# A change to a kernel

A Trainium2 kernel in raw Bass. Each change is traced through the code before it is run; then its result is given, and at the end why.

## The inputs

From the reference program:

~~~python
kernel_name = 'mk_xattn_seq_d2_seqx_r8_d2d27d'
~~~

The reference program's inputs, by name, type and shape:

~~~text
x: float32 [4, 256, 256]
ctx_2048: float32 [4, 512, 256]
mask_BxS2_bf1: bool [4, 512]
L0_xattn_ln1_w: float32 [256]
L0_xattn_ln1_b: float32 [256]
L0_xattn_q_w: float32 [256, 256]
L0_xattn_q_b: float32 [256]
L0_xattn_k_w: float32 [256, 256]
L0_xattn_k_b: float32 [256]
L0_xattn_v_w: float32 [256, 256]
L0_xattn_v_b: float32 [256]
L0_xattn_cproj_w: float32 [256, 256]
L0_xattn_cproj_b: float32 [256]
L0_xattn_ln2_w: float32 [256]
L0_xattn_ln2_b: float32 [256]
L0_xattn_fc_w: float32 [256, 1024]
L0_xattn_fc_b: float32 [1024]
L0_xattn_proj_w: float32 [1024, 256]
L0_xattn_proj_b: float32 [256]
L1_xattn_w_q: float32 [256, 256]
L1_xattn_w_k: float32 [256, 256]
L1_xattn_w_v: float32 [256, 256]
L1_xattn_w_o: float32 [256, 256]
L1_xattn_alpha: float32 []
~~~

## The kernel

This version passes the check below. Parts that the changes do not touch are left out, as marked.

~~~python
# ... lines 1 to 4 stand in the diff
F32R = mybir.dt.float32r
BF16 = mybir.dt.bfloat16
U8 = mybir.dt.uint8
ACT = mybir.ActivationFunctionType
ALU = mybir.AluOpType
AX = mybir.AxisListType
P = 128
B, LQ, D = 4, 256, 256
LK = 512
H, HD = 16, 16
INNER = 4 * D
EPS = 1e-5
GELU_SCALE = (2.0 / 3.141592653589793) ** 0.5
GELU_CUBIC = 0.044715
DC = D // P
TQ = LQ // P
TK = LK // P
FC = INNER // P
GH = 4
NG = H // GH
HC = P // HD
SLOTS = 8
# ... lines 27 to 30 left out
ROW_MAX = ROW_MASK + 1
ROWS = ROW_MAX + 3 * GH
# ... lines 33 to 35 left out
NS = NG * SLOTS
START = 7
U_CT, U_ZT, U_Q, U_K, U_V, PRE_USES = 0, 2, 3, 4, 6, 8
LN1_AT = 7
PRE_AT = {7: U_CT, 8: U_CT + 1, 9: U_ZT, 11: U_Q, 14: U_K, 22: U_K + 1}
V_AT = {36: 0, 38: 1}
POST_AT = {7: "OT", 8: "NT", 9: "CP", 11: "ZT", 13: "F0", 15: "F1", 16: "F2", 19: "F3", 20: "PJ0",
# ... lines 43 to 51 stand in the diff
GELU_CUBE, GELU_TANH, GELU_Y, GELU_SPLIT = 1, 2, 3, 4
LOAD_AT, STORE_AT = 8, 38
# ... lines 54 to 56 left out
(W_OT, W_NT, W_CP, W_ZT, W_F, W_PJ, W_CT, W_HT, W_G, W_S, W_PT, W_PC, W_DL) = 0, 2, 3, 4, 5, 9, 10, 12, 13, 14, 16, 18, 19
# ... lines 58 to 70 stand in the diff
        def sb(name, shape, dt=F32):
            return stack.enter_context(nc.sbuf_tensor(name, shape, dt))
        def ps(name, shape):
            return stack.enter_context(nc.psum_tensor(name, shape, F32))
        def sem(name):
            return stack.enter_context(nc.semaphore(name))
        ident = sb("ident", [P, P])
        ident_b = sb("ident_b", [P, P], BF16)
        sel_small = sb("sel_small", [3 * GH, GH])
        def pair(name, shape):
            return sb(name + "_h", shape, F32R), sb(name + "_l", shape, F32R)
# ... lines 82 to 84 left out
        wc = pair("wc", [P, DC, D])
        wf = pair("wf", [P, DC, INNER])
        wp = pair("wp", [P, FC, D])
        wa = pair("wa", [P, DC, D])
        wo = pair("wo", [P, DC, D])
# ... lines 90 to 95 left out
        cb = sb("cb", [P, D])
        pb = sb("pb", [P, D])
        alpha_c = sb("alpha_c", [P, 1])
        xz = sb("xz", [P, TQ, D])
        minus_half = sb("minus_half", [P, TQ])
# ... lines 101 to 107 stand in the diff
        qf = sb("qf", [P, DC, LQ])
# ... lines 109 to 121 stand in the diff
        with nc.sbuf_tensor("raw_late", [P, 5 * DC * D + 2 * FC * D], F32) as raw_late:
# ... lines 123 to 128 left out
        with nc.sbuf_tensor("ft2", [P, 2, 2 * LQ], F32) as ft2:
            pass
        pc = pair("pc", [P, TK, D])
        pT = pair("pT", [P, DC, LK])
        h = sb("h", [P, TQ, D])
        ln2 = sb("ln2", [P, TQ, 9])
        z2 = sb("z2", [P, TQ, D])
        pcx = sb("pcx", [P, TK, D])
        aT = pair("aT", [P, DC, LQ])
        rden = sb("rden", [P, TQ, H])
        fx2 = sb("fx2", [P, 2, 2 * LQ])
        stat1 = sb("stat1", [P, 4, TQ])
        sel = fx2[0:3 * GH].rearrange("p a n -> p (a n)").bitcast(BF16).rearrange("p (h n) -> p h n", h=GH)
# ... lines 142 to 150 stand in the diff
        om = ps("om", [P, 512])
        pre_ps = ps("pre_ps", [P, 512])
        post_ps = ps("post_ps", [P, 2, 512])
        om_rows = om[:, LQ:LQ + LQ // 2].bitcast(BF16)
        vec_in, bias_in, bc_in = sem("vec_in"), sem("bias_in"), sem("bc_in")
        wq_in, wk_in, wv_in, wc_in = sem("wq_in"), sem("wk_in"), sem("wv_in"), sem("wc_in")
        l1_in, wf_in, wp_in = sem("l1_in"), sem("wf_in"), sem("wp_in")
        x_in, mask_in, cx_in = sem("x_in"), sem("mask_in"), sem("cx_in")
        h_in, pcx_in, h_free = sem("h_in"), sem("pcx_in"), sem("h_free")
        last_h_in, last_cx_in = sem("last_h_in"), sem("last_cx_in")
        sel_in = sem("sel_in")
        pool_step = sem("pool_step")
        consts = sem("consts")
        dve_const = sem("dve_const")
        vec_ps, vec_done = sem("vec_ps"), sem("vec_done")
        bq_ps, bq_done, prep_ps, prep_done = sem("bq_ps"), sem("bq_done"), sem("prep_ps"), sem("prep_done")
# ... lines 167 to 173 stand in the diff
        kh_done, kr_done, km_done, k_parts = (
            sem("kh_done"), sem("kr_done"), sem("km_done"), sem("k_parts"))
        stacked = [sem("stacked0"), sem("stacked1")]
        s1_full, s1_free = sem("s1_full"), sem("s1_free")
# ... lines 178 to 191 stand in the diff
        def await_alone(eng, s, n):
            await_(eng, s, n)
            if not isinstance(n, int):
                eng.nop(nofuse=True)
# ... lines 196 to 202 stand in the diff
            return pre_ps[:]
# ... lines 204 to 213 stand in the diff
            return ap.rearrange("p (c d h) -> p c d h", c=DC, h=HC)
        def chunk(i):
            return slice(i * P, (i + 1) * P)
# ... lines 217 to 228 left out
        def residual(b):
            return xz if is_last(b) else h
        def context(b):
            return cx if is_last(b) else pcx
        def probs1(b):
            return context(b)[:].rearrange("p (t k) d -> p t (k d)", t=TQ)
# ... lines 235 to 238 left out
        def steps_at(b):
            return LAST_AT if is_last(b) else LATE_AT if isinstance(b, int) and b == B - 2 else POST_AT
        def pre_at(b):
            return EARLY_AT if isinstance(b, int) and b == 1 else PRE_AT
        def is_f(b, at):
            return steps_at(b).get(at, "")[:1] == "F"
        def chunk_of(b, at):
            return int(steps_at(b)[at][1])
# ... lines 247 to 321 left out
        def _(pe):
# ... lines 323 to 328 left out
            def products(terms, w, v, n, fresh, whole, start=True, stop=True):
                early, late = (((0, 0), (0, 1)), (1, 0)) if fresh is w else (((0, 0), (1, 0)), (0, 1))
                for i, (o, wi, vi) in enumerate(terms):
                    for k in range(n):
                        for a, c in early:
                            pe.matmul(o, wi(w[a], k), vi(v[c], k), start=start and i == k == a == c == 0, stop=False)
                whole()
                for i, (o, wi, vi) in enumerate(terms):
                    for k in range(n):
                        mm = pe.matmul(o, wi(w[late[0]], k), vi(v[late[1]], k), start=False,
                                       stop=stop and i == len(terms) - 1 and k == n - 1)
                return mm
# ... lines 341 to 390 left out
            def pv(b, g, k):
                if k == 0:
                    await_(pe, s2_free, NS * b + SLOTS * (g + 1))
                    pe.wait_ge(pre_free, PRE_USES * (b + 1))
                for j in range(GH):
                    mm = pe.matmul(om[32 * j:32 * j + VW, 0:LQ], vals[:, k, g * GH + j, :], probs[:, g % 2, j, k, :],
                                   start=k == 0, stop=k == TK - 1)
# ... lines 398 to 414 stand in the diff
                    o = open_(W_CT + c)
                    for k in range(TK):
                        mm = pe.transpose(o[:, chunk(k)], context(b)[:, k, chunk(c)], ident[:])
                    fill(mm, W_CT + c)
                elif step == "OT":
                    pe.wait_ge(o_done, NG * (b + 1))
# ... lines 421 to 436 stand in the diff
                    for c in range(DC):
                        for t in range(TQ):
# ... lines 439 to 445 stand in the diff
                                   for t in range(TQ)], act, w, DC, act, lambda: ready(src))
                    fill(mm, n)
                elif step[0] == "F":
                    i = int(step[1])
# ... lines 450 to 477 stand in the diff
                    i = int(step[2])
                    ready(W_S)
                    ready(W_S + 1)
                    o = open_(W_PT + i)
                    for j in range(2):
                        for t in range(TQ):
                            mm = pe.transpose(o[:, j * LQ + t * P:j * LQ + (t + 1) * P],
# ... lines 485 to 495 stand in the diff
                    pe.wait_ge(l1_in, 16 * 4)
# ... lines 497 to 577 left out
            def iteration(b, first, last):
                for at, ab, g, s, attends in slots(b, last):
# ... lines 580 to 591 left out
                    elif s == 0:
# ... lines 593 to 600 stand in the diff
            def pre(b, n):
# ... lines 602 to 604 left out
                if n < U_Q:
                    dst = zT[0][:].rearrange("p c n -> p (c n)") if n == U_ZT else cT[0][:, n - U_CT, :]
                    act.activation(dst, pre_bank(b, n), ACT.Copy).then_inc(pre_hi, 1)
# ... lines 608 to 631 left out
            def rows(b, g):
                act.wait_ge(rows_ps, NG * b + g + 1)
                act.activation(q_stack[ROW_MASK:ROWS, g * GH:(g + 1) * GH, :],
                               om_rows[ROW_MASK:ROWS, :].unsqueeze(1).to_broadcast([ROWS - ROW_MASK, GH, LQ]),
                               ACT.Copy).then_inc(rows_in, 1)
            def exp(b, g, s):
                if s == 0:
                    await_(act, pv_done, NG * b + g - 1)
                act.wait_ge(s2_full, NS * b + SLOTS * g + s + 1)
                k = 2 * (s % 2)
                act.activation(probs[:, g % 2, s // 2, k:k + 2, :],
# ... lines 643 to 691 stand in the diff
                if at in steps_at(b):
# ... lines 693 to 699 stand in the diff
                if steps_at(b).get(at - 1) in ("S0", "S1"):
                    exp1(b, int(steps_at(b)[at - 1][1]))
# ... lines 702 to 708 left out
            def load_post(b):
                act.wait_ge(h_free, 16 * (b + 1))
                act.dma_start(h[:], x[b].rearrange("(p t) d -> p t d", t=TQ)).then_inc(h_in, 16)
# ... lines 712 to 718 stand in the diff
                    act.wait_ge(prep_ps, 1)
                    act.activation(wa[0][:].rearrange("p c n -> p (c n)"), post_ps[:, 0, :], ACT.Copy, scale=L1_SCALE)\
                       .then_inc(w_hi, 1)
                elif step == "WO":
                    act.wait_ge(prep_ps, 4)
                    act.activation(wo[0][:].rearrange("p c n -> p (c n)"), post_ps[:, 0, :], ACT.Copy).then_inc(w_hi, 1)
# ... lines 725 to 772 left out
            def iteration(b, first, last):
                for at, ab, g, s, attends in slots(b, last):
# ... lines 775 to 788 left out
                    if not last:
# ... lines 790 to 802 stand in the diff
            def norm_stats(src, st, step, b):
                for t in range(TQ):
                    i = dve.bn_stats(st[:, t, 0:6], src[:, t, :])
                i.then_inc(step, 1)
                await_alone(dve, step, 3 * b + 1)
                for t in range(TQ):
                    i = dve.bn_aggr(st[:, t, 6:8], st[:, t, 0:6])
                i.then_inc(step, 1)
                dve.wait_ge(step, 3 * b + 2)
                dve.tensor_scalar(st[:, :, 8], st[:, :, 7], EPS, None, ALU.add).then_inc(step, 1)
            def norm_apply(src, st, z, rstd, b, done):
                dve.wait_ge(rstd, b + 1)
                for t in range(TQ):
                    i = dve.tensor_scalar(z[:, t, :], src[:, t, :], st[:, t, 6:7], st[:, t, 8:9], ALU.subtract, ALU.mult)
                i.then_inc(done, 1)
# ... lines 818 to 842 left out
            def split_max(b, g):
# ... lines 844 to 846 left out
                dve.wait_ge(s1_free, NS * b + SLOTS * (g + 1))
                await_(dve, rows_ps, NG * b + g)
                dve.tensor_copy(part[0], neg).then_inc(max_step, 1)
                dve.wait_ge(max_step, step + 1)
                dve.tensor_tensor(max_rest[:], neg, part[0], ALU.subtract).then_inc(max_step, 1)
                dve.wait_ge(max_step, step + 2)
                dve.tensor_copy(part[1], max_rest[:]).then_inc(max_step, 1)
# ... lines 854 to 898 stand in the diff
                elif step == "PC":
                    low(mixT[1], mixT[0], W_PC)
# ... lines 901 to 928 stand in the diff
            def prepare(step):
# ... lines 930 to 1009 left out
            def post_slot(b, at):
                if is_f(b, at - GELU_Y):
                    gelu_y(b, chunk_of(b, at - GELU_Y))
# ... lines 1013 to 1019 stand in the diff
            def pre_slot(b, at):
# ... lines 1021 to 1029 left out
            def iteration(b, first, last):
                for at, ab, g, s, attends in slots(b, last):
# ... lines 1032 to 1037 left out
                    if attends:
                        attend(ab, g, s)
# ... lines 1040 to 1050 stand in the diff
            def rstd(st, step, b, done):
                pool.wait_ge(step, 3 * b + 3)
                pool.tensor_tensor(st[:, :, 8], st[:, :, 8], minus_half[:], ALU.pow).then_inc(done, 1)
# ... lines 1054 to 1070 left out
            def pre_slot(b, at):
                before = pre_at(b).get(at - 1, 0)
# ... lines 1073 to 1078 left out
                if pre_at(b).get(at - 3) == U_Q:
                    query_low(b)
# ... lines 1081 to 1113 stand in the diff
                pool.wait_ge(pool_step, 2)
                pool.affine_select(out=ident[:], in_=ident[:], compare_op=ALU.not_equal, fill=1.0, base=0,
                                   pattern=[[-1, P]], channel_multiplier=1).then_inc(pool_step, 1)
                pool.affine_select(out=sel_small[:], in_=sel_small[:], compare_op=ALU.is_ge, fill=0.0, base=0,
                                   pattern=[[-3, GH]], channel_multiplier=1).then_inc(pool_step, 1)
# ... lines 1119 to 1133 left out
            def iteration(b, first, last):
                for at in range(START, START + NS):
                    if not last and at == LN1_AT:
                        rstd(ln1, ln1_step, b + 1, rstd1)
                    if not first:
                        post_slot(b - 1, at)
# ... lines 1140 to 1146 stand in the diff
        "L0_xattn_k_w", "L0_xattn_k_b", "L0_xattn_v_w", "L0_xattn_v_b", "L0_xattn_cproj_w", "L0_xattn_cproj_b",
# ... lines 1148 to 1168 left out
~~~

## The check

Each version is built for the chip and then run in the instruction-level simulator with its race detector on. The run must end, and the outputs must be finite and agree with the reference within bounds. A version can fail by a data race, a semaphore race, a deadlock, NaN or inf, wrong values, a read of memory that it has not written, or a refusal by the build. The simulator fills memory that was never written with NaN and refuses most reads of bytes that still belong to an earlier tile.

## Change 1, to the kernel above

~~~diff
--- before.py
+++ after.py
@@ -1,4 +1,5 @@
 from contextlib import ExitStack
+from dataclasses import dataclass
 import concourse.bass as bass
 from concourse import mybir
 F32 = mybir.dt.float32
@@ -43,9 +44,9 @@
            21: "PJ1", 22: "CT0", 23: "PJ2", 24: "CT1", 25: "PJ3", 26: "CX", 27: "HT", 28: "G", 30: "S0",
            31: "S1", 33: "PT0", 34: "PT1", 36: "PC", 37: "DL"}
 EARLY_AT = {7: U_CT, 8: U_CT + 1, 9: U_ZT, 10: U_Q, 14: U_K, 22: U_K + 1}
-LATE_AT = {7: "OT", 8: "NT", 9: "CP", 12: "ZT", 13: "F0", 15: "F1", 16: "F2", 18: "PJ0", 19: "F3",
-           21: "PJ1", 22: "CT0", 23: "PJ2", 24: "CT1", 25: "PJ3", 26: "CX", 27: "HT", 28: "G", 29: "S0",
-           31: "S1", 33: "PT0", 34: "PT1", 36: "PC", 37: "DL"}
+LATE_AT = {19: "OT", 20: "NT", 21: "CP", 23: "ZT", 24: "F0", 26: "F1", 27: "F2", 29: "PJ0", 30: "F3",
+           31: "PJ1", 32: "CT0", 34: "PJ2", 36: "CT1", 37: "PJ3", 38: "CX", 42: "HT", 43: "G", 44: "S0",
+           45: "S1", 50: "PT0", 51: "PT1", 54: "PC", 57: "DL"}
 PREP_AT = {8: "WA", 10: "WT", 12: "CB", 13: "WO", 14: "WC", 16: "WF0", 18: "WF1", 24: "WP0", 26: "WP1",
            38: "END"}
 PREP_LOW_AT = {11: "WT", 12: "WA", 13: "CB", 14: "WO", 15: "WC", 22: "WF0", 23: "WF1", 28: "WP1", 30: "WP0"}
@@ -58,13 +59,56 @@
 POST_BANK = (0, 1, 0, 1, 0, 1, 0, 1, 0, 1, 0, 0, 0, 1, 0, 1, 0, 1, 0, 1)
 LAST_ORDER = [W_OT, W_OT + 1, W_NT, W_CP, W_CT, W_CT + 1, W_ZT, W_F, W_F + 1, W_F + 2, W_F + 3, W_PJ,
               W_HT, W_G, W_S, W_S + 1, W_PT, W_PT + 1, W_PC, W_DL]
-LAST_AT = {7: "OT", 8: "NT", 9: "CP", 10: "CT0", 11: "CT1", 12: "ZT", 14: "F0", 15: "F1", 16: "F2",
-           18: "F3", 19: "PJ0", 20: "PJ1", 21: "PJ2", 22: "PJ3", 23: "CX", 24: "HT", 25: "G", 26: "S0",
+LAST_BANKS = 5
+LAST_AT = {7: "OT", 9: "NT", 10: "CP", 11: "CT0", 12: "CT1", 13: "ZT", 14: "F0", 15: "F1", 16: "F2",
+           17: "F3", 19: "PJ0", 20: "PJ1", 21: "PJ2", 22: "PJ3", 23: "CX", 24: "HT", 25: "G", 26: "S0",
            27: "S1", 29: "PT0", 30: "PT1", 31: "PC", 32: "DL"}
 POST_SPLITS = [W_NT, W_ZT, W_CT, W_CT + 1, W_HT, W_G, W_PT, W_PT + 1, W_PC]
 PRE_SPLITS = [U_CT, U_CT + 1, U_ZT]
 V_LN1W, V_LN1B, V_VB, V_LN2W, V_LN2B, V_FCB, VECS = 0, 2, 4, 6, 8, 10, 18
 STACK_DMAS = 2 * len(TERMS_Q) + 1
+SLOTS_LEFT = 64
+@dataclass
+class Chain:
+    first: int
+    banks: list
+    token: int
+    oT: object
+    aT: tuple
+    z2: object
+    y: tuple
+    pc: tuple
+    pT: tuple
+    fx: list
+    ft: list
+    rden: object
+    ln2: object
+    stat1: object
+    full: list
+    free: list
+    hi: object
+    cx_high: object
+    cx_split: object
+    xb_done: object
+    rden_done: object
+    ln2_step: object
+    rstd2: object
+    z2_done: object
+    hb_done: object
+    square: object
+    cube: object
+    tanh_done: object
+    y_done: object
+    y_hi: object
+    y_split: object
+    max1: object
+    d_step: object
+    def p1T(self):
+        return [t[:, 0:TK, :] for t in self.y]
+    def mixT(self):
+        return [t[:, TK:TK + DC, :] for t in self.y]
+    def gT(self):
+        return [t[:, TK + DC:TK + 2 * DC, :] for t in self.y]
 def build(nc, x, ctx, mask, ln1_w, ln1_b, q_w, q_b, k_w, k_b, v_w, v_b, cproj_w, cproj_b, ln2_w, ln2_b,
           fc_w, fc_b, proj_w, proj_b, l1_q, l1_k, l1_v, l1_o, alpha, out):
     with ExitStack() as stack:
@@ -101,7 +145,10 @@
         ln1 = sb("ln1", [P, TQ, 9])
         cx = sb("cx", [P, TK, D])
         zT = pair("zT", [P, DC, LQ])
-        cT = pair("cT", [P, DC, LK])
+        with nc.sbuf_tensor("cT_h", [P, DC, LK], F32R) as cT_h:
+            pass
+        oT_z = sb("oT_z", [P, NG, LQ])
+        cT = cT_h, sb("cT_l", [P, DC, LK], F32R)
         mask_u = sb("mask_u", [P, LK], U8)
         mask_f = sb("mask_f", [P, LK])
         mask_row = sb("mask_row", [1, LK], BF16)
@@ -109,13 +156,26 @@
         qp = sb("qp", [P, 3, DC, LQ], BF16)
         kf = sb("kf", [P, LK])
         kp = sb("kp", [P, 3, DC, LK], BF16)
-        q_stack = sb("q_stack", [ROWS, H, LQ], BF16)
-        k_stack = sb("k_stack", [ROWS, H, LK], BF16)
+        with nc.sbuf_tensor("q_stack", [ROWS, H, LQ], BF16) as q_stack, \
+                nc.sbuf_tensor("k_stack", [ROWS, H, LK], BF16) as k_stack:
+            pass
+        ft_z = sb("ft_z", [P, 4, 2 * LQ])
+        fx_z = sb("fx_z", [P, 4, 2 * LQ])
+        aT_z = pair("aT_z", [P, DC, LQ])
+        z2_z = sb("z2_z", [P, TQ, D])
+        rden_z = sb("rden_z", [P, TQ, H])
+        ln2_z = sb("ln2_z", [P, TQ, 9])
+        stat1_z = sb("stat1_z", [P, 4, TQ])
+        sb("stack_rest", [P, 456])
         vals = sb("vals", [P, TK, H, VW])
         neg_max = sb("neg_max", [P, 2, TQ, GH])
         max_rest = sb("max_rest", [P, TQ, GH])
         max_cols = sb("max_cols", [P, TQ, ROWS], BF16)
-        probs = sb("probs", [P, 2, GH, TK, LQ])
+        with nc.sbuf_tensor("probs", [P, 2, GH, TK, LQ], F32) as probs:
+            pass
+        pT_z = pair("pT_z", [P, DC, LK])
+        pc_z = pair("pc_z", [P, TK, D])
+        y_z = pair("y_z", [P, FC, LQ])
         oT = sb("oT", [P, NG, LQ])
         qk_rows = oT[0:1, 0:2, :]
         qk_perm = oT[0:1, 2:4, :]
@@ -142,9 +202,6 @@
         fx = [fx2[:, 0, :], fx2[:, 1, :], z2[:].rearrange("p c n -> p (c n)")]
         ft = [ft2[:, 0, :], ft2[:, 1, :],
               qf[:].rearrange("p c n -> p (c n)")]
-        p1T = [t[:, 0:TK, :] for t in y]
-        mixT = [t[:, TK:TK + DC, :] for t in y]
-        gT = [t[:, TK + DC:TK + 2 * DC, :] for t in y]
         raw_q, raw_k, raw_v = [probs[:, 1, 0, 0:2, :], probs[:, 1, 0, 2:4, :], probs[:, 1, 1, 0:2, :]]
         s1 = ps("s1", [P, 2, 512])
         s2 = ps("s2", [P, 2, 512])
@@ -167,7 +224,7 @@
         w_hi, w_lo = sem("w_hi"), sem("w_lo")
         prep_step, sel_done = sem("prep_step"), sem("sel_done")
         ln1_step, z1_done = sem("ln1_step"), sem("z1_done")
-        rstd1, rstd2 = sem("rstd1"), sem("rstd2")
+        rstd1 = sem("rstd1")
         pre_full, pre_free, pre_hi = sem("pre_full"), sem("pre_free"), sem("pre_hi")
         mask_done, row_done = sem("mask_done"), sem("row_done")
         qr_done, qm_done, q_parts = sem("qr_done"), sem("qm_done"), sem("q_parts")
@@ -178,14 +235,18 @@
         s2_full, s2_free = sem("s2_full"), sem("s2_free")
         max_step, max_split, rows_ps, rows_in = sem("max_step"), sem("max_split"), sem("rows_ps"), sem("rows_in")
         pv_done, o_done = sem("pv_done"), sem("o_done")
-        post_full = [sem("post_full0"), sem("post_full1")]
         post_free = [sem("post_free0"), sem("post_free1")]
-        post_hi = sem("post_hi")
-        cx_high, cx_split, xb_done, rden_done = sem("cx_high"), sem("cx_split"), sem("xb_done"), sem("rden_done")
-        h1_done, ln2_step, z2_done, hb_done = sem("h1_done"), sem("ln2_step"), sem("z2_done"), sem("hb_done")
-        square, cube, tanh_done = sem("square"), sem("cube"), sem("tanh_done")
-        y_done, y_hi, y_split = sem("y_done"), sem("y_hi"), sem("y_split")
-        max1, d_step = sem("max1"), sem("d_step")
+        def chain_sems(z):
+            return [sem(n + z) for n in ("post_hi", "cx_high", "cx_split", "xb_done", "rden_done", "ln2_step", "rstd2",
+                                         "z2_done", "hb_done", "square", "cube", "tanh_done", "y_done", "y_hi", "y_split",
+                                         "max1", "d_step")]
+        main = Chain(0, [post_ps[:, 0, :], post_ps[:, 1, :]], 1, oT, aT, z2, y, pc, pT, fx, ft, rden, ln2, stat1,
+                     [sem("post_full0"), sem("post_full1")], post_free, *chain_sems(""))
+        tail = Chain(B - 1, [s1[:, 0, :], s1[:, 1, :], s2[:, 0, :], s2[:, 1, :], pre_ps[:]], 0, oT_z, aT_z, z2_z, y_z, pc_z, pT_z,
+                     [fx_z[:, i, :] for i in range(4)], [ft_z[:, i, :] for i in range(4)], rden_z, ln2_z, stat1_z,
+                     [sem(f"tail_full{i}") for i in range(LAST_BANKS)], [sem(f"tail_free{i}") for i in range(LAST_BANKS)], *chain_sems("_z"))
+        def chain(b):
+            return tail if is_last(b) else main
         def await_(eng, s, n):
             if not isinstance(n, int) or n > 0:
                 eng.wait_ge(s, n)
@@ -196,7 +257,7 @@
         def is_last(b):
             return isinstance(b, int) and b == B - 1
         def bank_of(b, n):
-            return POST_BANK[n] if not is_last(b) else LAST_ORDER.index(n) % 2
+            return POST_BANK[n] if not is_last(b) else LAST_ORDER.index(n) % LAST_BANKS
         def pre_bank(b, n):
             if isinstance(b, int) and b == 0:
                 return (pre_ps[:], post_ps[:, 0, :], post_ps[:, 1, :])[n % 3]
@@ -204,10 +265,11 @@
         def post_use(b, n):
             bank = bank_of(b, n)
             before = POST_BANK[:n] if not is_last(b) else [bank_of(b, m) for m in LAST_ORDER[:LAST_ORDER.index(n)]]
-            return bank, POST_BANK.count(bank) * b + before.count(bank) + 1
+            whole = POST_BANK.count(bank) if not is_last(b) else 0
+            return bank, whole * (b - chain(b).first) + before.count(bank) + 1
         def split_count(b, n):
             splits = POST_SPLITS if not is_last(b) else [m for m in LAST_ORDER if m in POST_SPLITS]
-            return len(POST_SPLITS) * b + splits.index(n) + 1
+            return len(POST_SPLITS) * (b - chain(b).first) + splits.index(n) + 1
         def by_head(ap):
             return ap.rearrange("p (c h d) -> p c d h", c=DC, h=HC)
         def parts_of(ap):
@@ -398,17 +460,18 @@
                 if k == TK - 1:
                     mm.then_inc(pv_done, 1)
             def post(b, step):
+                ch, bi = chain(b), b - chain(b).first
                 def open_(n):
                     bank, count = post_use(b, n)
-                    await_(pe, post_free[bank], count)
-                    return post_ps[:, bank, :]
+                    await_(pe, ch.free[bank], count - 1 + ch.token)
+                    return ch.banks[bank]
                 def ready(n):
                     bank, count = post_use(b, n)
-                    pe.wait_ge(post_free[bank], count + 1)
+                    pe.wait_ge(ch.free[bank], count + ch.token)
                 def ready_high(n):
-                    pe.wait_ge(post_hi, split_count(b, n))
+                    pe.wait_ge(ch.hi, split_count(b, n))
                 def fill(mm, n):
-                    mm.then_inc(post_full[bank_of(b, n)], 1)
+                    mm.then_inc(ch.full[bank_of(b, n)], 1)
                 if step in ("CT0", "CT1"):
                     c = int(step[2])
                     wait_context(pe, b)
@@ -421,16 +484,16 @@
                     for t in range(TQ):
                         o = open_(W_OT + t)
                         for g in range(NG):
-                            mm = pe.transpose(o[:, chunk(g)], oT[:, g, chunk(t)], ident[:])
+                            mm = pe.transpose(o[:, chunk(g)], ch.oT[:, g, chunk(t)], ident[:])
                         fill(mm, W_OT + t)
                 elif step in ("NT", "ZT", "HT"):
                     n = {"NT": W_NT, "ZT": W_ZT, "HT": W_HT}[step]
-                    src = {"NT": z2, "ZT": z2, "HT": residual(b)}[step]
+                    src = {"NT": ch.z2, "ZT": ch.z2, "HT": residual(b)}[step]
                     if step == "NT":
                         ready(W_OT)
                         ready(W_OT + 1)
                     elif step == "ZT":
-                        pe.wait_ge(z2_done, b + 1)
+                        pe.wait_ge(ch.z2_done, bi + 1)
                     else:
                         ready(W_PJ)
                     o = open_(n)
@@ -439,7 +502,7 @@
                             mm = pe.transpose(o[:, c * LQ + t * P:c * LQ + (t + 1) * P], src[:, t, chunk(c)], ident[:])
                     fill(mm, n)
                 elif step in ("CP", "DL"):
-                    n, act, w, src = (W_CP, aT, wc, W_NT) if step == "CP" else (W_DL, mixT, wo, W_PC)
+                    n, act, w, src = (W_CP, ch.aT, wc, W_NT) if step == "CP" else (W_DL, ch.mixT(), wo, W_PC)
                     ready_high(src)
                     o = open_(n)
                     mm = products([(o[:, t * D:(t + 1) * D], lambda v, k, t=t: v[:, k, chunk(t)], lambda v, k: v[:, k, :])
@@ -450,28 +513,29 @@
                     ready_high(W_ZT)
                     o = open_(W_F + i)
                     mm = products([(o[:, j * LQ:(j + 1) * LQ], lambda w, k, f=2 * i + j: w[:, k, chunk(f)],
-                                    lambda v, k: v[:, k, :]) for j in range(2)], wf, aT, DC, aT, lambda: ready(W_ZT))
+                                    lambda v, k: v[:, k, :]) for j in range(2)], wf, ch.aT, DC, ch.aT, lambda: ready(W_ZT))
                     fill(mm, W_F + i)
                 elif step[:2] == "PJ":
                     i = int(step[2])
-                    pe.wait_ge(y_hi, 4 * b + i + 1)
-                    o = open_(W_PJ) if i == 0 else post_ps[:, bank_of(b, W_PJ), :]
+                    pe.wait_ge(ch.y_hi, 4 * bi + i + 1)
+                    o = open_(W_PJ) if i == 0 else ch.banks[bank_of(b, W_PJ)]
                     mm = products([(o[:, t * D:(t + 1) * D], lambda v, k, t=t: v[:, k + 2 * i, chunk(t)],
-                                    lambda v, k: v[:, k + 2 * i, :]) for t in range(TQ)], y, wp, 2, y,
-                                  lambda: pe.wait_ge(y_split, 4 * b + i + 1), start=i == 0, stop=i == 3)
+                                    lambda v, k: v[:, k + 2 * i, :]) for t in range(TQ)], ch.y, wp, 2, ch.y,
+                                  lambda: pe.wait_ge(ch.y_split, 4 * bi + i + 1), start=i == 0, stop=i == 3)
                     if i == 3:
                         fill(mm, W_PJ)
                 elif step == "G":
                     ready_high(W_HT)
                     o = open_(W_G)
                     mm = products([(o[:, c * LQ:(c + 1) * LQ], lambda w, k, c=c: w[:, k, chunk(c)], lambda v, k: v[:, k, :])
-                                   for c in range(DC)], wa, aT, DC, aT, lambda: ready(W_HT))
+                                   for c in range(DC)], wa, ch.aT, DC, ch.aT, lambda: ready(W_HT))
                     fill(mm, W_G)
                 elif step in ("S0", "S1"):
                     t = int(step[1])
                     ready_high(W_G)
                     o = open_(W_S + t)
-                    mm = products([(o, lambda v, k: v[:, k, chunk(t)], lambda v, k: v[:, k, :])], gT, pT, DC, gT,
+                    gT = ch.gT()
+                    mm = products([(o, lambda v, k: v[:, k, chunk(t)], lambda v, k: v[:, k, :])], gT, ch.pT, DC, gT,
                                   lambda: ready(W_G))
                     fill(mm, W_S + t)
                 elif step in ("PT0", "PT1"):
@@ -485,11 +549,11 @@
                                               probs1(b)[:, t, chunk(2 * i + j)], ident[:])
                     fill(mm, W_PT + i)
                 elif step == "PC":
-                    pe.wait_ge(cx_split, b + 1)
+                    pe.wait_ge(ch.cx_split, bi + 1)
                     o = open_(W_PC)
                     ready_high(W_PT + 1)
                     mm = products([(o[:, c * LQ:(c + 1) * LQ], lambda v, k, c=c: v[:, k, chunk(c)], lambda v, k: v[:, k, :])
-                                   for c in range(DC)], pc, p1T, TK, p1T, lambda: ready(W_PT + 1))
+                                   for c in range(DC)], ch.pc, ch.p1T(), TK, ch.p1T(), lambda: ready(W_PT + 1))
                     fill(mm, W_PC)
             def prepare(step):
                 if step == "WA":
@@ -593,8 +657,11 @@
                         for k in range(TK):
                             pv(b, NG - 1, k)
             def epilogue():
-                for step in LAST_AT.values():
-                    post(B - 1, step)
+                for at in range(START, START + SLOTS_LEFT):
+                    if at + NS in steps_at(B - 2):
+                        post(B - 2, steps_at(B - 2)[at + NS])
+                    if at in steps_at(B - 1):
+                        post(B - 1, steps_at(B - 1)[at])
             run(pe, iteration, prologue, epilogue)
         @block.scalar
         def _(act):
@@ -643,49 +710,53 @@
                                s2[:, s % 2, :].rearrange("p (k n) -> p k n", k=2), ACT.Exp).then_inc(s2_free, 1)
             def o_out(b, g):
                 act.wait_ge(pv_done, NG * b + g + 1)
-                act.activation(oT[:, g, :], om[:, 0:LQ], ACT.Copy).then_inc(o_done, 1)
+                act.activation(chain(b).oT[:, g, :], om[:, 0:LQ], ACT.Copy).then_inc(o_done, 1)
             def post(b, step):
+                ch, bi = chain(b), b - chain(b).first
                 def full(n):
                     bank, count = post_use(b, n)
-                    act.wait_ge(post_full[bank], count)
-                    return post_ps[:, bank, :]
+                    act.wait_ge(ch.full[bank], count)
+                    return ch.banks[bank]
                 def high(dst, n):
-                    act.activation(dst.rearrange("p c n -> p (c n)"), full(n), ACT.Copy).then_inc(post_hi, 1)
+                    act.activation(dst.rearrange("p c n -> p (c n)"), full(n), ACT.Copy).then_inc(ch.hi, 1)
                 if step in ("CT0", "CT1"):
                     c = int(step[2])
-                    act.activation(pT[0][:, c, :], full(W_CT + c), ACT.Copy).then_inc(post_hi, 1)
+                    act.activation(ch.pT[0][:, c, :], full(W_CT + c), ACT.Copy).then_inc(ch.hi, 1)
                 elif step in ("NT", "ZT", "HT"):
-                    high(aT[0][:], {"NT": W_NT, "ZT": W_ZT, "HT": W_HT}[step])
+                    high(ch.aT[0][:], {"NT": W_NT, "ZT": W_ZT, "HT": W_HT}[step])
                 elif step[0] == "F":
                     i = int(step[1])
                     ps_ = full(W_F + i)
-                    if i == 3:
-                        act.wait_ge(y_split, 4 * b + 1)
+                    if i >= len(ch.fx):
+                        act.wait_ge(ch.y_split, 4 * bi + i - len(ch.fx) + 1)
                     for j in range(2):
-                        a = act.activation(fx[i % 3][:, j * LQ:(j + 1) * LQ], ps_[:, j * LQ:(j + 1) * LQ], ACT.Identity,
+                        a = act.activation(ch.fx[i % len(ch.fx)][:, j * LQ:(j + 1) * LQ], ps_[:, j * LQ:(j + 1) * LQ], ACT.Identity,
                                            bias=bf[:, 2 * i + j:2 * i + j + 1])
-                    a.then_inc(post_free[bank_of(b, W_F + i)], 1)
+                    a.then_inc(ch.free[bank_of(b, W_F + i)], 1)
                 elif step == "G":
-                    high(gT[0], W_G)
+                    high(ch.gT()[0], W_G)
                 elif step in ("PT0", "PT1"):
                     i = int(step[2])
-                    high(p1T[0][:, 2 * i:2 * i + 2, :], W_PT + i)
+                    high(ch.p1T()[0][:, 2 * i:2 * i + 2, :], W_PT + i)
                 elif step == "PC":
-                    high(mixT[0], W_PC)
+                    high(ch.mixT()[0], W_PC)
             def exp1(b, t):
+                ch, bi = chain(b), b - chain(b).first
                 bank, count = post_use(b, W_S + t)
-                act.wait_ge(post_full[bank], count)
-                act.wait_ge(max1, 2 * b + t + 1)
-                act.wait_ge(cx_split, b + 1)
-                act.activation(probs1(b)[:, t, :], post_ps[:, bank, :], ACT.Exp, bias=stat1[:, 0, t:t + 1],
-                               accum_out=stat1[:, 1, t:t + 1]).then_inc(post_free[bank], 1)
+                act.wait_ge(ch.full[bank], count)
+                act.wait_ge(ch.max1, 2 * bi + t + 1)
+                act.wait_ge(ch.cx_split, bi + 1)
+                act.activation(probs1(b)[:, t, :], ch.banks[bank], ACT.Exp, bias=ch.stat1[:, 0, t:t + 1],
+                               accum_out=ch.stat1[:, 1, t:t + 1]).then_inc(ch.free[bank], 1)
             def gelu_tanh(b, i):
-                act.wait_ge(cube, 4 * b + i + 1)
-                act.activation(ft[i % 3], ft[i % 3], ACT.Tanh, scale=GELU_SCALE * GELU_CUBIC).then_inc(tanh_done, 1)
+                ch, bi = chain(b), b - chain(b).first
+                act.wait_ge(ch.cube, 4 * bi + i + 1)
+                act.activation(ch.ft[i % len(ch.ft)], ch.ft[i % len(ch.ft)], ACT.Tanh, scale=GELU_SCALE * GELU_CUBIC).then_inc(ch.tanh_done, 1)
             def gelu_high(b, i):
-                act.wait_ge(y_done, 4 * b + i + 1)
-                act.activation(y[0][:, 2 * i:2 * i + 2, :].rearrange("p c n -> p (c n)"), fx[i % 3], ACT.Copy)\
-                   .then_inc(y_hi, 1)
+                ch, bi = chain(b), b - chain(b).first
+                act.wait_ge(ch.y_done, 4 * bi + i + 1)
+                act.activation(ch.y[0][:, 2 * i:2 * i + 2, :].rearrange("p c n -> p (c n)"), ch.fx[i % len(ch.fx)], ACT.Copy)\
+                   .then_inc(ch.y_hi, 1)
             def post_slot(b, at):
                 if is_f(b, at - GELU_SPLIT):
                     gelu_high(b, chunk_of(b, at - GELU_SPLIT))
@@ -693,7 +764,7 @@
                     post(b, steps_at(b)[at])
                 if steps_at(b).get(at) == "CX":
                     wait_context(act, b)
-                    act.activation(pc[0][:], context(b)[:], ACT.Copy).then_inc(cx_high, 1)
+                    act.activation(chain(b).pc[0][:], context(b)[:], ACT.Copy).then_inc(chain(b).cx_high, 1)
                 if is_f(b, at - GELU_TANH):
                     gelu_tanh(b, chunk_of(b, at - GELU_TANH))
             def post_slot_end(b, at):
@@ -712,7 +783,7 @@
                 act.dma_start(pcx[:], ctx[b].rearrange("(p k) d -> p k d", k=TK)).then_inc(pcx_in, 16)
             def store(b):
                 bank, count = post_use(b, W_DL)
-                act.wait_ge(post_free[bank], count + 1)
+                act.wait_ge(chain(b).free[bank], count + chain(b).token)
                 act.dma_start(out[b].rearrange("(p t) d -> p t d", t=TQ), residual(b)[:]).then_inc(h_free, 16)
             def prepare(step):
                 if step == "WA":
@@ -790,13 +861,15 @@
                         pre_slot_end(b + 1, at)
                     if not first:
                         post_slot_end(b - 1, at)
-                    if not first and at == STORE_AT:
+                    if not first and not last and at == STORE_AT:
                         store(b - 1)
             def epilogue():
-                for at in range(START, START + NS):
-                    post_slot(B - 1, at)
-                    post_slot_end(B - 1, at)
-                store(B - 1)
+                for at in range(START, START + SLOTS_LEFT):
+                    for b, a in ((B - 2, at + NS), (B - 1, at)):
+                        post_slot(b, a)
+                        post_slot_end(b, a)
+                        if steps_at(b).get(a - 1) == "DL":
+                            store(b)
             run(act, iteration, prologue, epilogue)
         @block.vector
         def _(dve):
@@ -854,45 +927,48 @@
                 dve.wait_ge(max_step, step + 3)
                 dve.tensor_tensor(part[2], max_rest[:], part[1], ALU.subtract).then_inc(max_split, 1)
             def post(b, step):
+                ch, bi = chain(b), b - chain(b).first
+                aT, z2, rden, stat1 = ch.aT, ch.z2, ch.rden, ch.stat1
+                gT, p1T, mixT = ch.gT(), ch.p1T(), ch.mixT()
                 def full(n):
                     bank, count = post_use(b, n)
-                    dve.wait_ge(post_full[bank], count)
-                    return post_ps[:, bank, :]
+                    dve.wait_ge(ch.full[bank], count)
+                    return ch.banks[bank]
                 def low(dst, hi, n):
-                    dve.wait_ge(post_hi, split_count(b, n))
-                    dve.tensor_tensor(dst, post_ps[:, bank_of(b, n), :].rearrange("p (c n) -> p c n", c=dst.shape[1]),
-                                      hi.bitcast(F32), ALU.subtract).then_inc(post_free[bank_of(b, n)], 1)
+                    dve.wait_ge(ch.hi, split_count(b, n))
+                    dve.tensor_tensor(dst, ch.banks[bank_of(b, n)].rearrange("p (c n) -> p c n", c=dst.shape[1]),
+                                      hi.bitcast(F32), ALU.subtract).then_inc(ch.free[bank_of(b, n)], 1)
                 if step in ("CT0", "CT1"):
                     c = int(step[2])
-                    low(pT[1][:, c:c + 1, :], pT[0][:, c:c + 1, :], W_CT + c)
+                    low(ch.pT[1][:, c:c + 1, :], ch.pT[0][:, c:c + 1, :], W_CT + c)
                 elif step == "OT":
                     for t in range(TQ):
                         o = full(W_OT + t).rearrange("p (h e) -> p h e", h=H)
-                        dve.reciprocal(rden[:, t, :], o[:, :, HD]).then_inc(rden_done, 1)
-                        dve.wait_ge(rden_done, 2 * b + t + 1)
+                        dve.reciprocal(rden[:, t, :], o[:, :, HD]).then_inc(ch.rden_done, 1)
+                        dve.wait_ge(ch.rden_done, 2 * bi + t + 1)
                         dve.tensor_tensor(z2[:, t, :].rearrange("p (h d) -> p h d", h=H), o[:, :, 0:HD],
                                           rden[:, t, :].unsqueeze(2).to_broadcast([P, H, HD]), ALU.mult)\
-                           .then_inc(post_free[bank_of(b, W_OT + t)], 1)
+                           .then_inc(ch.free[bank_of(b, W_OT + t)], 1)
                 elif step in ("NT", "ZT", "HT"):
                     low(aT[1][:], aT[0][:], {"NT": W_NT, "ZT": W_ZT, "HT": W_HT}[step])
                 elif step == "CP":
                     o = full(W_CP)
-                    dve.wait_ge(xb_done, b + 1)
+                    dve.wait_ge(ch.xb_done, bi + 1)
                     dve.tensor_tensor(residual(b)[:].rearrange("p t n -> p (t n)"), o, residual(b)[:].rearrange("p t n -> p (t n)"), ALU.add)\
-                       .then_inc(post_free[bank_of(b, W_CP)], 1)
+                       .then_inc(ch.free[bank_of(b, W_CP)], 1)
                     bank, count = post_use(b, W_CP)
-                    dve.wait_ge(post_free[bank], count + 1)
-                    norm_stats(residual(b), ln2, ln2_step, b)
+                    dve.wait_ge(ch.free[bank], count + ch.token)
+                    norm_stats(residual(b), ch.ln2, ch.ln2_step, bi)
                 elif step == "PJ3":
                     o = full(W_PJ)
-                    dve.wait_ge(hb_done, b + 1)
+                    dve.wait_ge(ch.hb_done, bi + 1)
                     dve.tensor_tensor(residual(b)[:].rearrange("p t n -> p (t n)"), o, residual(b)[:].rearrange("p t n -> p (t n)"), ALU.add)\
-                       .then_inc(post_free[bank_of(b, W_PJ)], 1)
+                       .then_inc(ch.free[bank_of(b, W_PJ)], 1)
                 elif step == "G":
                     low(gT[1], gT[0], W_G)
                 elif step in ("S0", "S1"):
                     t = int(step[1])
-                    dve.tensor_reduce(stat1[:, 0, t:t + 1], full(W_S + t), AX.X, ALU.max, negate=True).then_inc(max1, 1)
+                    dve.tensor_reduce(stat1[:, 0, t:t + 1], full(W_S + t), AX.X, ALU.max, negate=True).then_inc(ch.max1, 1)
                 elif step in ("PT0", "PT1"):
                     i = int(step[2])
                     low(p1T[1][:, 2 * i:2 * i + 2, :], p1T[0][:, 2 * i:2 * i + 2, :], W_PT + i)
@@ -901,28 +977,31 @@
                 elif step == "DL":
                     for n in range(2):
                         bank, count = post_use(b, W_S + n)
-                        dve.wait_ge(post_free[bank], count + 1)
-                    dve.reciprocal(stat1[:, 2, :], stat1[:, 1, :]).then_inc(d_step, 1)
-                    dve.wait_ge(d_step, 2 * b + 1)
-                    dve.tensor_scalar(stat1[:, 3, :], stat1[:, 2, :], alpha_c[:, 0:1], None, ALU.mult).then_inc(d_step, 1)
-                    dve.wait_ge(d_step, 2 * b + 2)
+                        dve.wait_ge(ch.free[bank], count + ch.token)
+                    dve.reciprocal(stat1[:, 2, :], stat1[:, 1, :]).then_inc(ch.d_step, 1)
+                    dve.wait_ge(ch.d_step, 2 * bi + 1)
+                    dve.tensor_scalar(stat1[:, 3, :], stat1[:, 2, :], alpha_c[:, 0:1], None, ALU.mult).then_inc(ch.d_step, 1)
+                    dve.wait_ge(ch.d_step, 2 * bi + 2)
                     o = full(W_DL)
                     for t in range(TQ):
                         i = dve.scalar_tensor_tensor(residual(b)[:, t, :], o[:, t * D:(t + 1) * D], stat1[:, 3, t:t + 1], residual(b)[:, t, :],
                                                      ALU.mult, ALU.add)
-                    i.then_inc(post_free[bank_of(b, W_DL)], 1)
+                    i.then_inc(ch.free[bank_of(b, W_DL)], 1)
             def gelu_cube(b, i):
-                f = ft[i % 3]
-                dve.wait_ge(square, 4 * b + i + 1)
-                dve.scalar_tensor_tensor(f, f, 1.0 / GELU_CUBIC, fx[i % 3], ALU.add, ALU.mult).then_inc(cube, 1)
+                ch, bi = chain(b), b - chain(b).first
+                f = ch.ft[i % len(ch.ft)]
+                dve.wait_ge(ch.square, 4 * bi + i + 1)
+                dve.scalar_tensor_tensor(f, f, 1.0 / GELU_CUBIC, ch.fx[i % len(ch.fx)], ALU.add, ALU.mult).then_inc(ch.cube, 1)
             def gelu_y(b, i):
-                dve.wait_ge(tanh_done, 4 * b + i + 1)
-                dve.scalar_tensor_tensor(fx[i % 3], ft[i % 3], 1.0, fx[i % 3], ALU.add, ALU.mult)\
-                   .then_inc(y_done, 1)
+                ch, bi = chain(b), b - chain(b).first
+                dve.wait_ge(ch.tanh_done, 4 * bi + i + 1)
+                dve.scalar_tensor_tensor(ch.fx[i % len(ch.fx)], ch.ft[i % len(ch.ft)], 1.0, ch.fx[i % len(ch.fx)], ALU.add, ALU.mult)\
+                   .then_inc(ch.y_done, 1)
             def gelu_split(b, i):
-                hi, lo = [t[:, 2 * i:2 * i + 2, :].rearrange("p c n -> p (c n)") for t in y]
-                dve.wait_ge(y_hi, 4 * b + i + 1)
-                dve.tensor_tensor(lo, fx[i % 3], hi.bitcast(F32), ALU.subtract).then_inc(y_split, 1)
+                ch, bi = chain(b), b - chain(b).first
+                hi, lo = [t[:, 2 * i:2 * i + 2, :].rearrange("p c n -> p (c n)") for t in ch.y]
+                dve.wait_ge(ch.y_hi, 4 * bi + i + 1)
+                dve.tensor_tensor(lo, ch.fx[i % len(ch.fx)], hi.bitcast(F32), ALU.subtract).then_inc(ch.y_split, 1)
             def low_weights(dst, src, hi, n):
                 dve.wait_ge(w_hi, n)
                 return dve.tensor_tensor(dst, src, hi.bitcast(F32), ALU.subtract).then_inc(w_lo, 1)
@@ -1013,7 +1092,8 @@
                 if at - 1 in steps_at(b):
                     post(b, steps_at(b)[at - 1])
                 if steps_at(b).get(at - 2) == "CP":
-                    norm_apply(residual(b), ln2, z2, rstd2, b, z2_done)
+                    ch = chain(b)
+                    norm_apply(residual(b), ch.ln2, ch.z2, ch.rstd2, b - ch.first, ch.z2_done)
             def post_slot_end(b, at):
                 if is_f(b, at - GELU_CUBE):
                     gelu_cube(b, chunk_of(b, at - GELU_CUBE))
@@ -1040,11 +1120,12 @@
                     if not first:
                         post_slot_end(b - 1, at)
             def epilogue():
-                for at in range(START, START + NS):
-                    if is_f(B - 1, at - GELU_SPLIT):
-                        gelu_split(B - 1, chunk_of(B - 1, at - GELU_SPLIT))
-                    post_slot(B - 1, at)
-                    post_slot_end(B - 1, at)
+                for at in range(START, START + SLOTS_LEFT):
+                    for b, a in ((B - 2, at + NS), (B - 1, at)):
+                        if is_last(b) and is_f(b, a - GELU_SPLIT):
+                            gelu_split(b, chunk_of(b, a - GELU_SPLIT))
+                        post_slot(b, a)
+                        post_slot_end(b, a)
             run(dve, iteration, prologue, epilogue)
         @block.gpsimd
         def _(pool):
@@ -1081,33 +1162,37 @@
                 if two_before >= U_K:
                     key_low(b, two_before - U_K)
             def post(b, step):
+                ch, bi = chain(b), b - chain(b).first
                 if step == "NT":
                     wait_residual(pool, b)
-                    pool.tensor_tensor(residual(b)[:], residual(b)[:], cb[:].unsqueeze(1).to_broadcast([P, TQ, D]), ALU.add).then_inc(xb_done, 1)
+                    pool.tensor_tensor(residual(b)[:], residual(b)[:], cb[:].unsqueeze(1).to_broadcast([P, TQ, D]), ALU.add).then_inc(chain(b).xb_done, 1)
                 elif step == "CP":
-                    rstd(ln2, ln2_step, b, rstd2)
+                    rstd(ch.ln2, ch.ln2_step, bi, ch.rstd2)
                 elif step == "PJ0":
-                    pool.wait_ge(z2_done, b + 1)
-                    pool.tensor_tensor(residual(b)[:], residual(b)[:], pb[:].unsqueeze(1).to_broadcast([P, TQ, D]), ALU.add).then_inc(hb_done, 1)
+                    pool.wait_ge(ch.z2_done, bi + 1)
+                    pool.tensor_tensor(residual(b)[:], residual(b)[:], pb[:].unsqueeze(1).to_broadcast([P, TQ, D]), ALU.add).then_inc(ch.hb_done, 1)
                 elif step[0] == "F":
                     i = int(step[1])
                     bank, count = post_use(b, W_F + i)
                     if i == 2:
-                        pool.wait_ge(q_parts, min(b + 3, B) if isinstance(b, int) else b + 3)
-                    pool.wait_ge(post_free[bank], count + 1)
-                    pool.tensor_tensor(ft[i % 3], fx[i % 3], fx[i % 3], ALU.mult).then_inc(square, 1)
+                        pool.wait_ge(q_parts, min(b + 3, B))
+                    pool.wait_ge(ch.free[bank], count + ch.token)
+                    pool.tensor_tensor(ch.ft[i % len(ch.ft)], ch.fx[i % len(ch.fx)], ch.fx[i % len(ch.fx)], ALU.mult).then_inc(ch.square, 1)
             def gelu_split(b, i):
-                hi, lo = [t[:, 2 * i:2 * i + 2, :].rearrange("p c n -> p (c n)") for t in y]
-                pool.wait_ge(y_hi, 4 * b + i + 1)
-                pool.tensor_tensor(lo, fx[i % 3], hi.bitcast(F32), ALU.subtract).then_inc(y_split, 1)
+                ch, bi = chain(b), b - chain(b).first
+                hi, lo = [t[:, 2 * i:2 * i + 2, :].rearrange("p c n -> p (c n)") for t in ch.y]
+                pool.wait_ge(ch.y_hi, 4 * bi + i + 1)
+                pool.tensor_tensor(lo, ch.fx[i % len(ch.fx)], hi.bitcast(F32), ALU.subtract).then_inc(ch.y_split, 1)
             def post_slot(b, at):
                 if is_f(b, at - GELU_SPLIT) and not is_last(b):
                     gelu_split(b, chunk_of(b, at - GELU_SPLIT))
                 if at in steps_at(b):
                     post(b, steps_at(b)[at])
                 if steps_at(b).get(at - 1) == "CX":
-                    pool.wait_ge(cx_high, b + 1)
-                    pool.tensor_tensor(pc[1][:], context(b)[:], pc[0][:].bitcast(F32), ALU.subtract).then_inc(cx_split, 1)
+                    ch = chain(b)
+                    pool.wait_ge(ch.cx_high, b - ch.first + 1)
+                    pool.tensor_tensor(ch.pc[1][:], context(b)[:], ch.pc[0][:].bitcast(F32), ALU.subtract)\
+                        .then_inc(ch.cx_split, 1)
             def prologue():
                 pool.memset(ident[:], 0.0).then_inc(pool_step, 1)
                 pool.memset(sel_small[:], 1.0).then_inc(pool_step, 1)
@@ -1140,7 +1225,8 @@
                     if not last:
                         pre_slot(b + 1, at)
             def epilogue():
-                for at in range(START, START + NS):
+                for at in range(START, START + SLOTS_LEFT):
+                    post_slot(B - 2, at + NS)
                     post_slot(B - 1, at)
             run(pool, iteration, prologue, epilogue)
 _INS = ["x", "ctx_2048", "mask_BxS2_bf1", "L0_xattn_ln1_w", "L0_xattn_ln1_b", "L0_xattn_q_w", "L0_xattn_q_b",
~~~

### Trace

1. Hunks in order.
- Import of `dataclass`.
- `LATE_AT` moves to slots 19..57.
- `LAST_BANKS = 5`, a new `LAST_AT`, `SLOTS_LEFT = 64`, and class `Chain`.
- SBUF: `oT_z` over `cT_h`; `ft_z, fx_z, aT_z, z2_z, rden_z, ln2_z, stat1_z, stack_rest` over `q_stack`/`k_stack`; `pT_z, pc_z, y_z` over `probs`.
- Semaphores become two sets; `main` uses `post_ps`, `tail` uses `s1`, `s2`, `pre_ps`.
- `post_use`, `split_count` and `bank_of` count per chain.
- PE, Act, DVE and Pool `post` and gelu code goes through `ch` and `bi`.
- The four epilogues run batch 2 at `at + NS` and batch 3 at `at`; the store of batch 2 moves there.
- The `q_parts` wait loses its `isinstance` test.

2. Constructor. `Chain` has 16 fields up to `free`, then 17 semaphores. `chain_sems` makes 17 names, `post_hi` to `d_step`, in the field order `hi` to `d_step`. `main` and `tail` each pass 16 values before the star. `rstd2` is dropped from its old line, so no name is made twice. The semaphore growth is 26; the printed names leave room. Closed.

3. Sizes per partition.
- `cT_h` is 2*512*4 = 4096; `oT_z` is 4*256*4 = 4096.
- `q_stack` + `k_stack` are 8192 + 16384 = 24576. The replacements are 8192 + 8192 + 4096 + 2048 + 128 + 72 + 32 + 1824 = 24584, so the stack regions stay covered and the growth is tiny.
- `probs` is 32768; `pT_z` 8192, `pc_z` 8192 and `y_z` 16384 make 32768.
No later tensor falls into an old one unseen.

4. Does `oT_z` overwrite `cT_h` too early? Act writes it in `o_out(3, 0)` after `pv_done` 13. The V products of batch 3 run at slots 36 and 38 of iteration 2 (`V_AT`), ahead of that `pv` on PE. The Trainium skill states that matmuls complete in program order, so the `pv_done` increment covers the K and V reads. Iteration 3 prepares no batch 4. Closed by `act.wait_ge(pv_done, NG * b + g + 1)`.

5. Does the tail overwrite `q_stack`, `k_stack` or `probs` while attention needs them? The tail's first write there is `rden_z`, by DVE after `full(W_OT)`. PE fills `W_OT` after `pe.wait_ge(o_done, NG * (b + 1))`, that is 16. That needs all `pv` of batch 3, hence all exps and all scores. `pT_z`, `pc_z` and `y_z` come later on the same chain. Ordered.

6. Tail PSUM. `open_` waits `count - 1 + 0`, so the first use of each of the five banks waits for nothing on `tail_free`. Last readers: `s1` by the max path, which feeds the scores; `s2` by exp; `pre_ps` through `pre_free >= PRE_USES * 4` in `pv`. All lie before `o_done` 16, and PE runs OT first. `om` is not a tail bank, so no collision with `o_out`.

7. Tail bank order by `LAST_ORDER` index % 5: OT 0, 1; NT 2; CP 3; CT 4, 0; ZT 1; F 2, 3, 4, 0; PJ 1; HT 2; G 3; S 4, 0; PT 1, 2; PC 3; DL 4. `LAST_AT` visits steps in that order. For CT1 the count on bank 0 is 2, so it waits for free 1, which OT0's multiply gives. F3 waits for 2 (CT1's `low`), S1 for 3 (F3's Act copy). Each use has one increment, and the next use opens only after it, so increments from DVE and Act cannot trade places. `hi`: NT 1, CT0 2, CT1 3, ZT 4, HT 5, G 6, PT 7 and 8, PC 9; Act issues in that order.

8. Main counts. `first` 0 and `token` 1 give back the old expressions: `open_` waits `count`, `ready` waits `count + 1`. `LATE_AT` keeps the old step order, only later. Slots 19..38 run in iteration 3, 39..57 as epilogue slots 7..25; CX at 38 leaves its Pool split to `a = 39`, slot 7, which `post_slot(B - 2, at + NS)` runs. No step is skipped or run twice.

9. Slot deadlock in the merged epilogue. Pool at slot 10 (tail CP) waits for DVE's `norm_stats` at slot 11; by then DVE needs only `xb_done` (Pool slot 9), PE's CP and Act's high parts. Main S0 at 44 is slot 12: DVE reduces it in slot 13, batch 2 first, and Act's `exp1` waits there. Main DL is PE slot 25, DVE slot 26, and Act's `store(2)` waits in slot 26. Tail S0 is PE slot 26, `exp1` slot 27. All engines take batch 2 before batch 3, so no cycle appears.

10. Gelu. Tail `fx`, `ft` hold four buffers, so `i >= len(ch.fx)` never holds and no chunk reuses one. Main F3 at 30 waits for `y_split` 9, which Pool gives at slot 28 (F0 at 24, plus 4). Main `z2` becomes `fx[2]` at F2, slot 27, after ZT's transposes at 23. Main `qf` is written after `q_parts` 4; no query preparation follows. DVE splits the tail's chunks through `is_last(b)`, Pool the others, so each is split once.

11. Buffers within the tail: ZT's Act write to `aT_z` waits for ZT's transposes, issued by PE after CP's products. `exp1` writes `cx` only after `cx_split` 1, and after CT0/CT1 have read it. Residuals differ: `xz` for batch 3, `h` for batch 2. Separate `oT` also frees late OT at 19 from `o_out(3, 0)`.

12. Stores. `steps_at(b).get(a - 1) == "DL"` fires at `a = 58` (slot 26) and `a = 33`, each after the wait for DL's free count. Iteration 3 no longer stores batch 2, so there is no double store.

13. `pool.wait_ge(q_parts, min(b + 3, B))`: with integers, batch 0 waits 3, batch 1 waits 4, batches 2 and 3 wait 4. With a register-valued `b`, `min` would need a comparison the old form avoided. The body of `run` is left out. `await_alone` suggests such a value may exist, but no printed line makes one. This stays open.

14. Do shifted main steps meet attention badly in iteration 3? NT at 20 waits for DVE slot 20, the same gap as before (8 after 7). ZT at 23 waits for `norm_apply` in DVE slot 23. The order of `post_slot` and `attend` within a slot is left out; the gaps between steps are kept or widened, save F3 to PJ1, whose y is ready at slot 30.

15. Weighing: the riskiest new accesses are tail writes over attention memory and banks, closed by `pe.wait_ge(o_done, NG * (b + 1))`. The only open point is the `min` under a possible register loop, which no printed line establishes. The forecast is a pass.

Verdict before the run: it passes the check (chance of passing: 75 in 100).

### Result

The version passed the check.

## Why change 1 passed

A near version failed with a data race:

~~~text
RaceCondition: Single-core race (core 0)
READ(y_l) without proper synchronization with prior op WRITE(y_l) which is DVE instruction #197, but this READ is only synchronized with DVE instructions through #195.
Prior Instruction I-3800 : DVE TensorTensor wait:S[post_hi]>=6 out=[dt.float32r@y_l_set+1536:[[2048, 128], [1, 512]]] in=[dt.float32@post_ps_set+512:[[1024, 128], [1, 512]], dt.float32@y_h_set+1536:[[2048, 128], [1, 512]]] op=AluOpType.subtract  update:S[post_free1]++1
[cut]
~~~

From that version to this one (the hunks that bear on the fault; 12 others are left out):

~~~diff
--- before.py
+++ after.py
@@ -533,5 +535,6 @@
                     ready_high(W_G)
                     o = open_(W_S + t)
-                    mm = products([(o, lambda v, k: v[:, k, chunk(t)], lambda v, k: v[:, k, :])], ch.gT(), ch.pT, DC, ch.gT(),
+                    gT = ch.gT()
+                    mm = products([(o, lambda v, k: v[:, k, chunk(t)], lambda v, k: v[:, k, :])], gT, ch.pT, DC, gT,
                                   lambda: ready(W_G))
                     fill(mm, W_S + t)
~~~

The easiest break is list identity. `products` picks its order by `fresh is w`. If true, `w[0]` is used early and `w[1]` only after `whole()`. `Chain.gT()` builds a new list per call. Step S therefore binds `gT = ch.gT()` once and passes that object as both `w` and `fresh`, so `gT[1]` is read only after `ready(W_G)`. The old kernel was protected by its single shared list `gT`.

The near version passed `ch.gT()` twice. `fresh is w` was then false, early became `((0, 0), (1, 0))`, and in S0 `gT[1]` was multiplied before `ready(W_G)`, with only `ready_high(W_G)` and the `open_(W_S)` wait on the other bank before it, neither of which covers DVE's write of `gT[1]`.

The message fits. I-3800 writes `y_l_set+1536`, and 1536 = 6*256, where `TK + DC` is 6, the start of `gT`. Its `post_hi` wait of 6 is `split_count` of `W_G` for batch 0, and `post_free1` matches `POST_BANK[13]`, which is 1. The reader is cut, likely S0's early matmul.

The other calls hold: PC's `p1T()` copies serve `v`, where false is right, and DL calls `mixT()` once. The rule comes from the code's `is` test; the message shows the missing order.

On a chip. No chip run of this version is shown, and a pass in the simulator leaves that open.

The trace in hindsight. The forecast was right, but no step checked `fresh is w`, the place where the near version broke; step 2 checked `Chain` fields only. Steps 4 to 7, on reused memory and banks, carried the verdict, and their counts hold.

Step 14 is false: "the gaps between steps are kept or widened, save F3 to PJ1". CP to ZT also shrinks from 3 slots to 2 (9, 12 to 21, 23), and S0 to S1 from 2 to 1 (29, 31 to 44, 45).

The result settles step 13's doubt about `min`: the build accepts it. Steps 4, 13 and 14 leaned on left-out lines: pre-stage code, the body of `run`, and the order within a slot.

To carry over. When shared lists become methods that build a new list per call, check every `is` comparison that receives them: two calls give two objects, which here moved a read of the low half ahead of its wait.
